# Message-row pipeline deepened from two groups ahead to three, with the PSUM and SBUF buffers rearranged to make room

A Trainium2 kernel in raw Bass, reviewed for correctness before it was run.

## The reference

~~~python
import numpy as np
import jax
import jax.numpy as jnp
def _softmax(x, axis=-1):
    return jax.nn.softmax(x, axis=axis)
def _gelu(x):
    return jax.nn.gelu(x, approximate=True)
def _silu(x):
    return jax.nn.silu(x)
def _sigmoid(x):
    return jax.nn.sigmoid(x)
def _layernorm(x, axis=-1, eps=1e-05):
    m = jnp.mean(x, axis=axis, keepdims=True)
    v = jnp.var(x, axis=axis, keepdims=True)
    return (x - m) / jnp.sqrt(v + eps)
def _scatter_add(tgt, idx, src, axis=0):
    return tgt.at[idx].add(src)
def _segment_sum(src, seg, n):
    return jax.ops.segment_sum(src, seg, n)
kernel_name = 'mk_gnn_ffn_d2_gnn_r32_84ba40'
def setup_inputs(seed: int=0):
    np.random.seed(seed)
    _w = jnp.asarray
    def _rec_inputs():
        import jax
        import jax.numpy as jnp
        _gk = jax.random.key(seed)
        x = -0.0002117 + 1 * jax.random.normal(jax.random.fold_in(_gk, 1), (3125, 256), jnp.float32)
        src = jax.random.randint(jax.random.fold_in(_gk, 2), (50000,), 0, 3125, jnp.int32)
        dst = jax.random.randint(jax.random.fold_in(_gk, 3), (50000,), 0, 3125, jnp.int32)
        _o = jnp.argsort(dst, stable=True)
        src = src[_o]
        dst = dst[_o]
        edge_attr_3 = -1.09012e-05 + 0.99985 * jax.random.normal(jax.random.fold_in(_gk, 12), (50000, 3), jnp.float32)
        edge_weight = jax.random.uniform(jax.random.fold_in(_gk, 14), (50000,), jnp.float32, 0.0, 1)
        return (x, src, dst, edge_attr_3, edge_weight)
    x, src, dst, edge_attr_3, edge_weight = _rec_inputs()
    def _L0_gnn_setup():
        import jax, jax.numpy as jnp
        import numpy as np
        N_NODES = 3125
        key = jax.random.key(seed)
        k = jax.random.split(key, 7)
        N, E, F_IN, F_OUT = (N_NODES, 100000, 256, 256)
        stdv = 1.0 / np.sqrt(F_OUT)
        return {'x': jax.random.normal(k[0], (N, F_IN), dtype=jnp.float32), 'edge_row': jax.random.randint(k[1], (E,), 0, N, dtype=jnp.int32), 'edge_col': jax.random.randint(k[2], (E,), 0, N, dtype=jnp.int32), 'edge_val': jax.random.uniform(k[3], (E,), dtype=jnp.float32), 'weight': jax.random.uniform(k[4], (F_IN, F_OUT), dtype=jnp.float32, minval=-stdv, maxval=stdv), 'learnable_diag': 0.01 * jax.random.normal(k[5], (F_IN,), dtype=jnp.float32), 'bias': jax.random.uniform(k[6], (F_OUT,), dtype=jnp.float32, minval=-stdv, maxval=stdv)}
    _L0_gnn_all = _L0_gnn_setup()
    _L0_gnn_in = {k: v for k, v in _L0_gnn_all.items() if k in ('weight', 'learnable_diag', 'bias')}
    del _L0_gnn_all
    def _L0_ffn_setup():
        import jax, jax.numpy as jnp
        import numpy as np
        B, S, H, F, E, K = (8, 128, 256, 512, 16, 2)
        EPS = 1e-05
        key = jax.random.key(seed)
        ks = jax.random.split(key, 9)
        sc = 0.02
        return {'x': jax.random.normal(ks[0], (B, S, H), dtype=jnp.float32), 'gate_w': jax.random.normal(ks[1], (H, E), dtype=jnp.float32) * sc, 'gate_b': jnp.zeros((E,), dtype=jnp.float32), 'w1': jax.random.normal(ks[2], (E, H, F), dtype=jnp.float32) * sc, 'b1': jnp.zeros((E, F), dtype=jnp.float32), 'w2': jax.random.normal(ks[3], (E, F, H), dtype=jnp.float32) * sc, 'b2': jnp.zeros((E, H), dtype=jnp.float32), 'gamma': jnp.ones((H,), dtype=jnp.float32), 'beta': jnp.zeros((H,), dtype=jnp.float32)}
    _L0_ffn_all = _L0_ffn_setup()
    _L0_ffn_in = {k: v for k, v in _L0_ffn_all.items() if k in ('gate_w', 'gate_b', 'w1', 'b1', 'w2', 'b2', 'gamma', 'beta')}
    del _L0_ffn_all
    def _L1_gnn_setup():
        import jax, jax.numpy as jnp
        import numpy as np
        N = 50000
        E = 12500
        IN = 256
        H = 8
        D = 32
        EF = 3
        key = jax.random.key(seed)
        ks = jax.random.split(key, 8)
        x = jax.random.normal(ks[0], (N, IN), dtype=jnp.float32)
        edge_index = jax.random.randint(ks[1], (2, E), 0, N, dtype=jnp.int64)
        edge_attr = jax.random.normal(ks[2], (E, EF), dtype=jnp.float32)
        W = jax.random.normal(ks[3], (H * D, IN), dtype=jnp.float32) * np.float32(np.sqrt(2.0 / (IN + H * D)))
        a_src = jax.random.normal(ks[4], (H, D), dtype=jnp.float32) * np.float32(np.sqrt(2.0 / (H + D)))
        a_dst = jax.random.normal(ks[5], (H, D), dtype=jnp.float32) * np.float32(np.sqrt(2.0 / (H + D)))
        edge_W = jax.random.normal(ks[6], (H * D, EF), dtype=jnp.float32) * np.float32(np.sqrt(2.0 / (EF + H * D)))
        edge_b = jnp.zeros((H * D,), dtype=jnp.float32)
        bias = jnp.zeros((H * D,), dtype=jnp.float32)
        return {'x': x, 'W': W, 'a_src': a_src, 'a_dst': a_dst, 'edge_W': edge_W, 'edge_b': edge_b, 'bias': bias, 'edge_attr': edge_attr, 'edge_index': edge_index}
    _L1_gnn_all = _L1_gnn_setup()
    _L1_gnn_in = {k: v for k, v in _L1_gnn_all.items() if k in ('W', 'a_src', 'a_dst', 'edge_W', 'edge_b', 'bias')}
    del _L1_gnn_all
    def _L1_ffn_setup():
        import jax, jax.numpy as jnp
        import numpy as np
        C = 256
        HID = 1024
        E = 8
        TEMP = 1.0
        key = jax.random.key(seed)
        ks = jax.random.split(key, 7)
        x = jax.random.normal(ks[0], (8, 512, C), dtype=jnp.float32)
        W1 = jax.random.normal(ks[1], (C, HID), dtype=jnp.float32) * 0.02
        b1 = jnp.zeros((HID,), dtype=jnp.float32)
        Wg = jax.random.normal(ks[2], (HID, E), dtype=jnp.float32) * 0.02
        bg = jnp.zeros((E,), dtype=jnp.float32)
        Wd = jax.random.normal(ks[3], (E, HID, C), dtype=jnp.float32) * 0.02
        bd = jnp.zeros((E, C), dtype=jnp.float32)
        return {'x': x, 'W1': W1, 'b1': b1, 'Wg': Wg, 'bg': bg, 'Wd': Wd, 'bd': bd}
    _L1_ffn_all = _L1_ffn_setup()
    _L1_ffn_in = {k: v for k, v in _L1_ffn_all.items() if k in ('W1', 'b1', 'Wg', 'bg', 'Wd', 'bd')}
    del _L1_ffn_all
    return {'x': x, 'src': src, 'dst': dst, 'edge_attr_3': edge_attr_3, 'edge_weight': edge_weight, 'L0_gnn_weight': _L0_gnn_in['weight'], 'L0_gnn_learnable_diag': _L0_gnn_in['learnable_diag'], 'L0_gnn_bias': _L0_gnn_in['bias'], 'L0_ffn_gate_w': _L0_ffn_in['gate_w'], 'L0_ffn_gate_b': _L0_ffn_in['gate_b'], 'L0_ffn_w1': _L0_ffn_in['w1'], 'L0_ffn_b1': _L0_ffn_in['b1'], 'L0_ffn_w2': _L0_ffn_in['w2'], 'L0_ffn_b2': _L0_ffn_in['b2'], 'L0_ffn_gamma': _L0_ffn_in['gamma'], 'L0_ffn_beta': _L0_ffn_in['beta'], 'L1_gnn_W': _L1_gnn_in['W'], 'L1_gnn_a_src': _L1_gnn_in['a_src'], 'L1_gnn_a_dst': _L1_gnn_in['a_dst'], 'L1_gnn_edge_W': _L1_gnn_in['edge_W'], 'L1_gnn_edge_b': _L1_gnn_in['edge_b'], 'L1_gnn_bias': _L1_gnn_in['bias'], 'L1_ffn_W1': _L1_ffn_in['W1'], 'L1_ffn_b1': _L1_ffn_in['b1'], 'L1_ffn_Wg': _L1_ffn_in['Wg'], 'L1_ffn_bg': _L1_ffn_in['bg'], 'L1_ffn_Wd': _L1_ffn_in['Wd'], 'L1_ffn_bd': _L1_ffn_in['bd']}
def reference(x, src, dst, edge_attr_3, edge_weight, L0_gnn_weight, L0_gnn_learnable_diag, L0_gnn_bias, L0_ffn_gate_w, L0_ffn_gate_b, L0_ffn_w1, L0_ffn_b1, L0_ffn_w2, L0_ffn_b2, L0_ffn_gamma, L0_ffn_beta, L1_gnn_W, L1_gnn_a_src, L1_gnn_a_dst, L1_gnn_edge_W, L1_gnn_edge_b, L1_gnn_bias, L1_ffn_W1, L1_ffn_b1, L1_ffn_Wg, L1_ffn_bg, L1_ffn_Wd, L1_ffn_bd):
    import jax
    import jax.numpy as jnp
    def _L0_gnn_ref(x, edge_row, edge_col, edge_val, weight, learnable_diag, bias):
        import jax, jax.numpy as jnp
        import numpy as np
        N_NODES = 3125
        gathered = edge_val[:, None] * x[edge_col]
        e1 = jax.ops.segment_sum(gathered, edge_row, num_segments=N_NODES)
        e2 = e1 * (learnable_diag + 1.0)
        e4 = x - e2
        out = e4 @ weight + bias
        return out
    def _L0_ffn_ref(x, gate_w, gate_b, w1, b1, w2, b2, gamma, beta):
        import jax, jax.numpy as jnp
        import numpy as np
        B, S, H, F, E, K = (8, 128, 256, 512, 16, 2)
        EPS = 1e-05
        gate_logits = x @ gate_w + gate_b
        topk_vals, topk_idx = jax.lax.top_k(gate_logits, K)
        topk_w = jax.nn.softmax(topk_vals, axis=-1)
        h = jax.nn.relu(jnp.einsum('bsh,ehf->bsef', x, w1) + b1)
        expert_out = jnp.einsum('bsef,efh->bseh', h, w2) + b2
        sel = jnp.take_along_axis(expert_out, topk_idx[:, :, :, None], axis=2)
        moe = jnp.sum(topk_w[..., None] * sel, axis=2)
        y = x + moe
        mu = jnp.mean(y, axis=-1, keepdims=True)
        var = jnp.var(y, axis=-1, keepdims=True)
        return (y - mu) / jnp.sqrt(var + EPS) * gamma + beta
    def _L1_gnn_ref(x, W, a_src, a_dst, edge_W, edge_b, bias, edge_attr, edge_index):
        import jax, jax.numpy as jnp
        import numpy as np
        N = 50000
        E = 12500
        IN = 256
        H = 8
        D = 32
        EF = 3
        n = x.shape[0]
        h = (x @ W.T).reshape(n, H, D)
        src, dst = (edge_index[0], edge_index[1])
        h_src = h[src]
        h_dst = h[dst]
        alpha = jnp.einsum('ehd,hd->eh', h_src, a_src) + jnp.einsum('ehd,hd->eh', h_dst, a_dst)
        enc = jax.nn.relu(edge_attr @ edge_W.T + edge_b).reshape(-1, H, D)
        alpha = alpha + jnp.sum(enc * h_dst, axis=-1)
        alpha = jnp.where(alpha >= 0, alpha, 0.2 * alpha)
        amax = jax.ops.segment_max(alpha, dst, num_segments=n)
        ex = jnp.exp(alpha - amax[dst])
        denom = jax.ops.segment_sum(ex, dst, num_segments=n)
        attn = ex / jnp.maximum(denom[dst], 1e-10)
        out = jax.ops.segment_sum(h_src * attn[..., None], dst, num_segments=n)
        return out.reshape(n, H * D) + bias
    def _L1_ffn_ref(x, W1, b1, Wg, bg, Wd, bd):
        import jax, jax.numpy as jnp
        import numpy as np
        C = 256
        HID = 1024
        E = 8
        TEMP = 1.0
        orig_shape = x.shape
        xf = x.reshape(-1, orig_shape[-1])
        H = jax.nn.gelu(xf @ W1 + b1, approximate=False)
        probs = jax.nn.softmax((H @ Wg + bg) / TEMP, axis=-1)
        assign = jnp.argmax(probs, axis=-1)
        out = jnp.zeros_like(xf)
        for e in range(Wd.shape[0]):
            y = H @ Wd[e] + bd[e]
            sel = (assign == e)[:, None]
            out = out + jnp.where(sel, probs[:, e:e + 1] * y, 0.0)
        return out.reshape(orig_shape)
    edge_index = jnp.stack([src, dst])
    x = x + _L0_gnn_ref(_layernorm(x, axis=-1), src, dst, edge_weight, L0_gnn_weight, L0_gnn_learnable_diag, L0_gnn_bias)
    x = x + _L0_ffn_ref(_layernorm(x, axis=-1)[None], L0_ffn_gate_w, L0_ffn_gate_b, L0_ffn_w1, L0_ffn_b1, L0_ffn_w2, L0_ffn_b2, L0_ffn_gamma, L0_ffn_beta)[0]
    x = x + _L1_gnn_ref(_layernorm(x, axis=-1), L1_gnn_W, L1_gnn_a_src, L1_gnn_a_dst, L1_gnn_edge_W, L1_gnn_edge_b, L1_gnn_bias, edge_attr_3, edge_index)
    x = x + _L1_ffn_ref(_layernorm(x, axis=-1)[None], L1_ffn_W1, L1_ffn_b1, L1_ffn_Wg, L1_ffn_bg, L1_ffn_Wd, L1_ffn_bd)[0]
    return x
_drawn_inputs = setup_inputs
def setup_inputs(seed=0):
    import zlib
    import numpy as np
    out = dict(_drawn_inputs(seed))
    spreads = {'L0_ffn_gate_b': (0.0, 0.317),
     'L0_ffn_b1': (0.0, 0.8),
     'L0_ffn_b2': (0.0, 0.297),
     'L0_ffn_gamma': (1.0, 0.2),
     'L0_ffn_beta': (0.0, 0.1),
     'L1_gnn_edge_b': (0.0, 0.371),
     'L1_gnn_bias': (0.0, 0.1),
     'L1_ffn_b1': (0.0, 0.8),
     'L1_ffn_bg': (0.0, 0.8),
     'L1_ffn_bd': (0.0, 0.8)}
    factors = {'L0_gnn_learnable_diag': 6.414, 'L1_ffn_W1': 7.327, 'L1_ffn_Wg': 7.704, 'L1_ffn_Wd': 8.0}
    for name, (base, spread) in spreads.items():
        noise = np.random.default_rng([zlib.crc32(name.encode()), seed]).standard_normal(out[name].shape)
        drawn = base * np.exp(spread * noise) if base else spread * noise
        out[name] = jnp.asarray(drawn.astype(out[name].dtype))
    for name, factor in factors.items():
        out[name] = (out[name] * factor).astype(out[name].dtype)
    return out
~~~

## The kernel before

This version passed the check below.

Parts that the change does not touch are left out, as marked.

~~~python
import concourse.bass as bass
from concourse import mybir
from concourse.alu_op_type import AluOpType as ALU
from contextlib import ExitStack, contextmanager
F32 = mybir.dt.float32
I32 = mybir.dt.int32
BF16 = mybir.dt.bfloat16
ACT = mybir.ActivationFunctionType
AX = mybir.AxisListType.X
P = 128
N = 3125
C = 256
KC = C // P
NT = (N + P - 1) // P
NPAD = NT * P
E = 50000
EP, EJ = 125, 400
G = 4
GE = G * P
NG = (E + NT * (GE - 1)) // GE
H, D = 8, 32
E0, F0 = 16, 512
# ... lines 23 to 26 left out
EPS = 1e-5
RW = C + 4
DUMP = E + GE
BG = 4
NB = (NG + BG - 1) // BG
BC = BG * G
ET = 2 * G * P + P
ZROW = NPAD
BIG = 2.0 ** 100
class Chain:
    def __init__(self, eng, sem):
        self.eng, self.sem, self.base, self.n = eng, sem, 0, 0
    def __call__(self, ins):
        self.n += 1
        ins.then_inc(self.sem, 1)
        self.eng.wait_ge(self.sem, self.base + self.n)
    def turn(self, i, per):
        self.start, self.per = (self.base + self.n if not hasattr(self, "start") else self.start), per
        self.base, self.n = self.start + i * per, 0
# ... lines 46 to 49 left out
class Pool_:
    def __init__(self, nc, ctx, tag):
        self.nc, self.ctx, self.tag = nc, ctx, tag
    def sb(self, name, shape, dt=F32):
        return self.ctx.enter_context(self.nc.sbuf_tensor(f"{self.tag}_{name}", shape, dt))
    def ps(self, name, shape, dt=F32):
        return self.ctx.enter_context(self.nc.psum_tensor(f"{self.tag}_{name}", shape, dt))
    def sem(self, name):
        sem = self.nc.alloc_semaphore(f"{self.tag}_{name}")
# ... lines 59 to 77 left out
def constants(nc, a, cst):
    ip = cst["ip"]
    s_pool, s_chain = a.sem("pool"), a.sem("chain")
    with nc.Block() as block:
        @block.gpsimd
        def _(pool):
            nc.gpsimd.iota(cst["iota"][:], pattern=[[1, P]], base=0, channel_multiplier=0,
                           allow_small_or_imprecise_dtypes=True).then_inc(s_pool, 1)
            nc.gpsimd.iota(ip[:], pattern=[[0, 1]], base=0, channel_multiplier=1,
                           allow_small_or_imprecise_dtypes=True).then_inc(s_pool, 1)
        @block.vector
        def _(dve):
# ... lines 90 to 95 left out
def window_columns(link, V, cst, total_ps, w, wide):
    K = NT
# ... lines 98 to 122 left out
def plan_edges(nc, a, A, cst, ek, rec1, tab1, mtab, mask, seen, buckets, starts, gbs, ewz, x, s_x, mean, scale, unsorted, dump):
    K = NT
# ... lines 125 to 146 left out
    with nc.Block() as block:
        @block.scalar
        def _(act):
            nc.scalar.dma_start(wn[:], A["L1_gnn_edge_W"].rearrange("(o p) c -> p o c", p=P)).then_inc(s_wn, 16)
            nc.scalar.dma_start(enc[3:4, :], A["L1_gnn_edge_b"].unsqueeze(0)).then_inc(s_bias, 16)
            act.wait_ge(s_turned, 1)
            nc.scalar.copy(enc[0:3, :], turned[0:3, 0:C]).then_inc(s_enc, 1)
            act.wait_ge(s_src, 16)
            nc.scalar.copy(rec1[:EP, :, 0], src[:EP]).then_inc(s_of, 1)
            act.wait_ge(s_dst, 16)
            nc.scalar.copy(rec1[:EP, :, 1], dst[:EP]).then_inc(s_of, 1)
            act.wait_ge(s_in, 32)
            nc.scalar.copy(rec1[:EP, :, 2:5], attr[:EP]).then_inc(s_of, 1)
            nc.scalar.copy(rec1[:EP, :, 6], ew[:EP]).then_inc(s_of, 1)
            act.wait_ge(s_edge, 3)
            act.wait_ge(s_keys, 1)
# ... lines 163 to 180 left out
        def _(pool):
# ... lines 182 to 184 left out
            nc.gpsimd.iota(dump[:].rearrange("p a q -> p (a q)"), pattern=[[P, 3 * BG * G]], base=DUMP, channel_multiplier=1,
                           allow_small_or_imprecise_dtypes=True).then_inc(s_none, 1)
            nc.gpsimd.iota(edge[:], pattern=[[-2, K]], base=1, channel_multiplier=0,
                           allow_small_or_imprecise_dtypes=True).then_inc(s_edge, 1)
            pool.wait_ge(s_edge, 1)
            nc.gpsimd.tensor_scalar(edge[:], edge[:], 0.5, None, ALU.mult).then_inc(s_edge, 1)
# ... lines 191 to 251 left out
        def _(pe):
# ... lines 253 to 257 left out
            nc.tensor.matmul(below_ps[:, 0:K], cst["lower"][:EP, :], count[:EP, 0, :], start=True, stop=True)
            nc.tensor.matmul(total_ps[0][:, 0:K], cst["ones"][:EP, :], count[:EP, 0, :], start=True, stop=True).then_inc(s_sums, 1)
            for k in range(K):
                pe.wait_ge(s_seen, k + 1)
# ... lines 262 to 265 left out
            pe.wait_ge(s_enc, 1)
            nc.tensor.matmul(turned[0:1, C:C + 1], cst["ones"][:EP, 0:1], falls[:EP], start=True, stop=True).then_inc(s_fell, 1)
            pe.wait_ge(s_count, 2)
            nc.tensor.matmul(total_ps[1][:, 0:K], cst["ones"][:EP, :], count[:EP, 1, :], start=True, stop=True).then_inc(s_sums, 1)
            for k in range(2):
                pe.wait_ge(s_wide, k + 1)
# ... lines 272 to 304 left out
def order_edges(nc, a, cst, rec, table, mask, seen, unsorted):
# ... lines 306 to 316 left out
    with nc.Block() as block:
        @block.vector
        def _(dve):
            with guarded(dve, only_if):
                link, V = Chain(dve, s_chain), nc.vector
                for d, (shift, K) in enumerate(digits):
# ... lines 323 to 348 left out
                    for s2 in range(2):
                        V.tensor_copy(ix[s2][:EP], pos[:EP, s2 * B:s2 * B + B]).then_inc(s_full[s2], 1)
                        V.tensor_copy(rw[s2][:EP], rec[:EP, s2 * B:s2 * B + B, :]).then_inc(s_full[s2], 1)
                    with dve.Fori(1, turns) as i:
                        for s2 in range(2):
                            dve.wait_ge(s_free[s2], i * (16 * B) + done)
                            V.tensor_copy(ix[s2][:EP], pos[:EP, bass.ds(i * (2 * B) + s2 * B, B)]).then_inc(s_full[s2], 1)
                            V.tensor_copy(rw[s2][:EP], rec[:EP, bass.ds(i * (2 * B) + s2 * B, B), :]).then_inc(s_full[s2], 1)
        @block.tensor
        def _(pe):
            with guarded(pe, only_if):
                for d, (shift, K) in enumerate(digits):
                    pe.wait_ge(s_count, d + 1)
                    nc.tensor.matmul(below_ps[:, 0:K], cst["lower"][:EP, :], count[:EP, 0:K], start=True, stop=True)
                    nc.tensor.matmul(total_ps[:, 0:K], cst["ones"][:EP, :], count[:EP, 0:K], start=True, stop=True).then_inc(s_sums, 1)
        @block.gpsimd
        def _(pool):
            with guarded(pool, only_if):
                for d in range(len(digits)):
                    with pool.Fori(0, turns) as i:
                        for s in range(2):
                            pool.wait_ge(s_full[s], (i + 1) * 2 + d * turns * 2)
                            pool.sem_inc(s_begin, 1)
                            for b in range(B):
                                nc.gpsimd.indirect_dma_start(
                                    table, bass.IndirectOffsetOnAxis(ap=ix[s][:EP, b:b + 1], axis=0),
                                    rw[s][:EP, b, :], None).then_inc(s_free[s], 16)
                    for s in range(2):
                        pool.wait_ge(s_free[s], (d + 1) * turns * 16 * B)
        @block.sync
        def _(sp):
            with guarded(sp, only_if):
                for d in range(len(digits)):
                    for s in range(2):
                        sp.wait_ge(s_free[s], (d + 1) * turns * 16 * B)
                    if d + 1 < len(digits):
                        sp.dma_start(rec[:EP], table[0:E].rearrange("(p j) r -> p j r", p=EP)).then_inc(s_back, 16)
                        sp.wait_ge(s_back, 16 * (d + 1))
def message_rows(nc, a, A, cst, n, tab1, starts, buckets, gbs, dump, mtab, etab, segtab, ix1, penn, wts, s_w1, s_wts,
                 x, mean, scale, agg):
    H8 = H
    RO, RL, ES, SR = 4, 7, 8, 3 * BG
    RS, late = RO + RL, E0 // 2
    (home, starti), (nhome, nbucket), (hgb, gb) = starts, buckets, gbs
    sorted1 = a.sb("sorted1", [P, SR, G * 8])
    et = [a.sb(f"et{s}", [P, ET], BF16) for s in range(ES)]
    hott = [a.sb(f"hott{s}", [P, G, P]) for s in range(2)]
    rw = [a.sb(f"rw{s}", [P, G, RW])[:] for s in range(RO)]
    lent = wts["w1"][:, late:].rearrange("p e k f -> p (e k f)")[:, 0:RL * G * RW]
    rw += [lent.rearrange("p (s q r) -> p s q r", s=RL, r=RW)[:, s] for s in range(RL)]
    ix, low = a.sb("ix", [P, NG, G], I32), a.sb("low", [P, BG, G])
    fields, left = [a.sb(f"fields{s}", [P, BC, PF], BF16) for s in range(2)], a.sb("left", [P, BC, 3])
    rcb = [a.sb(f"rcb{s}", [P, BC, 32], BF16) for s in range(2)]
    prep = a.sb("prep", [P, BC, H8], BF16)
    shift, spot = a.sb("shift", [P, NT]), a.sb("spot", [P, 2])
    same, seg = a.sb("same", [P, P + 1]), [a.sb(f"seg{s}", [P, 2, P], BF16) for s in range(2)]
    isend, lines = a.sb("isend", [P, P], BF16), a.sb("lines", [P, P], BF16)
    p_hot = [a.ps(f"p_hot{s}", [P, 2 * G * P], BF16) for s in range(2)]
    p_m = [a.ps(f"p_m{s}", [P, G, C]) for s in range(2)]
    p_line, p_end = a.ps("p_line", [P, 2 * G * P], BF16), a.ps("p_end", [P, 512])
    p_cnt = p_end[:, P:P + BC]
    (s_chain, s_ix, s_hot, s_turned, s_hott, s_eth, s_mm, s_rw, s_id, s_go, s_fields, s_rcb, s_rct, s_place, s_prep,
     s_line, s_seg, s_back, s_isend, s_cnt, s_penn, s_clear, s_lines) = (a.sem(m) for m in (
         "chain", "ix", "hot", "turned", "hott", "eth", "mm", "rw", "id", "go", "fields", "rcb", "rct", "place", "prep",
         "line", "seg", "back", "isend", "cnt", "penn", "clear", "lines"))
    s_shift, s_n, s_agg, s_here, s_sum, s_took, s_bias = (
        a.sem(m) for m in ("shift", "n", "agg", "here", "sum", "took", "bias"))
    s_rows = [a.sem(f"rows{s}") for s in range(RS)]
    s_tile, s_free = [a.sem(f"tile{s}") for s in range(8)], [a.sem(f"free{s}") for s in range(RS)]
    s_store, s_segst = [a.sem(f"store{s}") for s in range(ES)], [a.sem(f"segst{s}") for s in range(2)]
    rows = sorted1[:].rearrange("p g (q r) -> p g q r", r=8)
    def groups(t):
        return range(t * BG, min(t * BG + BG, NG))
    def flat(t):
        at = groups(t)
        return sorted1[:, at[0] % SR:at[0] % SR + len(at), :].rearrange("p g (q r) -> p (g q) r", r=8)
    def landed(eng):
        for s in range(RS):
            eng.wait_ge(s_free[s], 16 * G * ((NG - s + RS - 1) // RS))
    with nc.Block() as block:
        @block.sync
        def _(sp):
# ... lines 431 to 439 left out
            def store(g):
                sp.wait_ge(s_eth, g + 1)
                sp.dma_start(etab[g], et[g % ES][:]).then_inc(s_store[g % ES], 16)
            def store_seg(t):
                w = len(groups(t)) * G * H8
                sp.wait_ge(s_seg, t + 1)
                sp.dma_start(segtab[t, 0:w], seg[t % 2][0:w]).then_inc(s_segst[t % 2], 16)
            def load_sums(g):
# ... lines 448 to 450 left out
                elif g == 0:
                    landed(sp)
                sp.dma_start(rw[g % RS][:].rearrange("p q r -> p (q r)"),
                             mtab[bass.ds(at, GE), :].rearrange("(p q) r -> p (q r)", p=P)).then_inc(s_rows[g % RS], 16)
            for g in range(9):
                load(g)
            for g in range(NG):
# ... lines 458 to 462 left out
                if g % 6 == 5 and g // 6 < late:
                    e = g // 6
                    sp.dma_start(wts["w1"][:, e], A["L0_ffn_w1"][e].rearrange("(k p) f -> p k f", p=P)).then_inc(s_w1, 16)
            small_weights(sp, A, wts, s_wts)
            store_seg(NB - 1)
# ... lines 468 to 470 left out
            for e in range(late, E0):
                sp.dma_start(wts["w1"][:, e], A["L0_ffn_w1"][e].rearrange("(k p) f -> p k f", p=P)).then_inc(s_w1, 16)
            for k in range(ES):
                sp.wait_ge(s_store[k], 16 * ((NG - k + ES - 1) // ES))
            for k in range(2):
                sp.wait_ge(s_segst[k], 16 * ((NB - k + 1) // 2))
        @block.vector
        def _(dve):
            link, V = Chain(dve, s_chain), nc.vector
            def records(t):
# ... lines 481 to 492 left out
                V.tensor_tensor(ix[:, gs[0]:gs[-1] + 1, :], part, spare, ALU.add).then_inc(s_ix, 1)
            def attributes(t):
                gs, f = groups(t), fields[t % 2]
                at, w = slice(gs[0] % SR, gs[0] % SR + len(gs)), len(gs) * G
# ... lines 497 to 508 left out
                link(V.tensor_scalar(ix1[:, gs[0]:gs[-1] + 1, :], part, spot[:, 0:1], None, ALU.add))
            def hots(g):
                if g >= ES:
                    dve.wait_ge(s_store[g % ES], 16 * (g // ES))
                    dve.wait_ge(s_cnt, (g - ES) // BG + 1)
                V.tensor_tensor(et[g % ES][:, 0:G * P].rearrange("p (q d) -> p q d", q=G), bc(cst["iota"][:], 1, G),
                                bc(rows[:, g % SR, :, 1], 2, P), ALU.is_equal).then_inc(s_hot, 1)
            def messages(g):
                dve.wait_ge(s_mm, g + 1)
                if g >= RS:
                    dve.wait_ge(s_free[g % RS], 16 * G * (g // RS))
                V.tensor_tensor(rw[g % RS][:, :, 0:C], p_m[g % 2][:], bc(rows[:, g % SR, :, 6], 2, C), ALU.mult).then_inc(s_rw, 1)
            def segments(t):
                w = len(groups(t)) * G * H8
# ... lines 523 to 529 left out
            def counts(t):
                w = len(groups(t)) * G
                dve.wait_ge(s_cnt, t + 1)
                V.tensor_scalar(penn[:, t * BC:t * BC + w], p_cnt[:, 0:w], -1.0, BIG, ALU.add, ALU.mult).then_inc(s_penn, 1)
            def own_rows():
                V.tensor_tensor(shift[:], mean[:], scale[:], ALU.mult).then_inc(s_shift, 1)
                for i in range(0, NT, 2):
                    V.tensor_scalar(n[:, i, :], x[:, i, :], mean[:, i:i + 1], scale[:, i:i + 1], ALU.add, ALU.mult).then_inc(s_n, 1)
            def homes(g):
                dve.wait_ge(s_rows[g % RS], 16 * (g // RS + 1))
                link(V.tensor_scalar(low[:, g % 2], rw[g % RS][:, :, C], nhome[:, g:g + 1], None, ALU.add))
                if g >= 2:
                    dve.wait_ge(s_sum, g - 1)
                V.tensor_tensor(hott[g % 2][:], bc(cst["iota"][:], 1, G), bc(low[:, g % 2], 2, P),
                                ALU.is_equal).then_inc(s_here, 1)
            def take(g):
                b = dve.value_load(hgb[0:1, g:g + 1], min_val=0, max_val=NT - 1)
                to = agg[:, bass.ds(b, 1), :].rearrange("p a c -> p (a c)")
                dve.wait_ge(s_sum, g + 1)
                V.tensor_tensor(to, to, p_m[g % 2][:, 0, :], ALU.add).then_inc(s_took, 1)
                dve.wait_ge(s_took, g + 1)
            def bias(i):
                if i == 0:
                    dve.wait_ge(s_wts, 16 * SMALL)
                V.tensor_tensor(x[:, i, :], x[:, i, :], wts["bi"][:], ALU.add).then_inc(s_bias, 1)
            own_rows()
            for s in range(RS):
                link(V.memset(rw[s][:, :, C:RW], 0.0))
            for s in range(2):
                V.memset(rcb[s][:], 0.0).then_inc(s_clear, 1)
            link(V.memset(same[:], 0.0))
            link(V.tensor_scalar(spot[:, 0:1], cst["ip"][:], float(ZROW), None, ALU.add))
            link(V.tensor_scalar(spot[:, 1:2], spot[:, 0:1], -1.0, None, ALU.mult))
            records(0)
            attributes(0)
            hots(0)
            hots(1)
            for g in range(NG):
                t = g // BG
                if g + 2 < NG:
                    if (g + 2) % BG == 0:
                        records(t + 1)
                    hots(g + 2)
                messages(g)
                if g % BG == 2 and t + 1 < NB:
                    attributes(t + 1)
                if g % BG == 1:
                    segments(t)
                if g % BG == 3 or g == NG - 1:
                    counts(t)
            dve.wait_ge(s_agg, 1)
            homes(0)
            for g in range(NG):
                if g + 1 < NG:
                    homes(g + 1)
                take(g)
                if 0 <= g - 4 < NT:
                    bias(g - 4)
        @block.tensor
        def _(pe):
            T = nc.tensor
            def turn(g):
                t, k, to = g // BG, g % BG, p_hot[g % 2]
                pe.wait_ge(s_rcb, t + 1)
                pe.wait_ge(s_hot, g + 1)
                if g >= 2:
                    pe.wait_ge(s_eth, g - 1)
                T.transpose(to[:, G * P:(G + 1) * P], rcb[t % 2][:, k * G:(k + 1) * G, :].rearrange("p q f -> p (q f)"),
                            cst["identb"][:]).then_inc(s_rct, 1)
                for q in range(G):
                    last = T.transpose(to[:, q * P:(q + 1) * P], et[g % ES][:, q * P:(q + 1) * P], cst["identb"][:])
                last.then_inc(s_turned, 1)
            def products(g):
                b = pe.value_load(gb[0:1, g:g + 1], min_val=0, max_val=NT - 1)
                node = n[:, bass.ds(b, 1), :].rearrange("p a c -> p (a c)")
                pe.wait_ge(s_hott, g + 1)
                if g >= 2:
                    pe.wait_ge(s_rw, g - 1)
                for q in range(G):
                    last = T.matmul(p_m[g % 2][:, q, :], hott[g % 2][:, q, :], node, start=True, stop=True)
                last.then_inc(s_mm, 1)
            def turn_places(t):
                w = len(groups(t)) * G * H8
                pe.wait_ge(s_prep, t + 1)
                if t:
                    pe.wait_ge(s_lines, t)
                T.transpose(p_line[0:w, 0:P], prep[:].rearrange("p c h -> p (c h)")[:, 0:w], cst["identb"][:]).then_inc(s_line, 1)
            def turn_ends(t):
                w = len(groups(t)) * G * H8
                pe.wait_ge(s_seg, t + 1)
                if t:
                    pe.wait_ge(s_penn, t)
                T.matmul(p_end[:, 0:w], seg[t % 2][0:w, 1, :], cst["identb"][0:w, 0:w], start=True, stop=True).then_inc(s_back, 1)
            def count(t):
                gs = groups(t)
                pe.wait_ge(s_isend, t + 1)
                for g in gs:
                    for q in range(G):
                        c = (g - gs[0]) * G + q
                        last = T.matmul(p_cnt[:, c:c + 1], et[g % ES][:, q * P:(q + 1) * P], isend[:, c * H8:c * H8 + 1],
                                        start=True, stop=True)
                last.then_inc(s_cnt, 1)
            def sums(g):
                pe.wait_ge(s_rows[g % RS], 16 * (g // RS + 1))
                pe.wait_ge(s_here, g + 1)
                if g >= 2:
                    pe.wait_ge(s_took, g - 1)
                else:
                    pe.wait_ge(s_rw, NG)
                for q in range(G):
                    last = T.matmul(p_m[g % 2][:, 0, :], hott[g % 2][:, q, :], rw[g % RS][:, q, 0:C],
                                    start=(q == 0), stop=(q == G - 1))
                last.then_inc(s_sum, 1)
            turn(0)
            turn(1)
            pe.wait_ge(s_n, NT)
            for g in range(NG):
                t = g // BG
                products(g)
                if g + 2 < NG:
                    turn(g + 2)
                if g % BG == 0:
                    turn_places(t)
                if g % BG == 1:
                    turn_ends(t)
                if g % BG == 3 or g == NG - 1:
                    count(t)
            for g in range(NG):
                sums(g)
        @block.scalar
        def _(act):
            S = nc.scalar
            def copy_turned(g):
                act.wait_ge(s_turned, g + 1)
                if g >= 2:
                    act.wait_ge(s_mm, g - 1)
                S.copy(hott[g % 2][:].rearrange("p q d -> p (q d)"), p_hot[g % 2][:, 0:G * P]).then_inc(s_hott, 1)
                if g >= ES:
                    act.wait_ge(s_store[g % ES], 16 * (g // ES))
                S.copy(et[g % ES][:, G * P:ET], p_hot[g % 2][:, 0:(G + 1) * P]).then_inc(s_eth, 1)
            def replicate(t):
                w = len(groups(t)) * G
                if t == 0:
                    act.wait_ge(s_clear, 2)
                act.wait_ge(s_place, t + 1)
                if t:
                    act.wait_ge(s_line, t)
                S.copy(prep[:, 0:w, :], bc(flat(t)[:, :, 1], 2, H8)).then_inc(s_prep, 1)
                act.wait_ge(s_fields, t + 1)
                if t >= 2:
                    act.wait_ge(s_rct, BG * (t - 1))
                S.copy(rcb[t % 2][:, 0:w, 0:3 * PF].rearrange("p c (i f) -> p c i f", f=PF),
                       bc(fields[t % 2][:, 0:w, :], 2, 3)).then_inc(s_rcb, 1)
            def ids(g):
                if g % BG == 0:
                    act.wait_ge(s_place, g // BG + 1)
                if g >= RS:
                    act.wait_ge(s_free[g % RS], 16 * G * (g // RS))
                S.copy(rw[g % RS][:, :, C:C + 1], rows[:, g % SR, :, 0:1]).then_inc(s_id, 1)
            def copy_places(t):
                w = len(groups(t)) * G * H8
                act.wait_ge(s_line, t + 1)
                if t:
                    act.wait_ge(s_seg, t)
                S.copy(lines[0:w], p_line[0:w, 0:P]).then_inc(s_lines, 1)
            def copy_ends(t):
                w = len(groups(t)) * G * H8
                act.wait_ge(s_back, t + 1)
                if t:
                    act.wait_ge(s_cnt, t)
                S.copy(isend[:, 0:w], p_end[:, 0:w]).then_inc(s_isend, 1)
            act.wait_ge(s_shift, 1)
            for i in range(1, NT, 2):
                S.activation(n[:, i, :], x[:, i, :], ACT.Identity, bias=shift[:, i:i + 1],
                             scale=scale[:, i:i + 1]).then_inc(s_n, 1)
            replicate(0)
            copy_turned(0)
            copy_turned(1)
            for g in range(NG):
                ids(g)
                if (g + 2) % BG == 0 and g + 2 < NG:
                    replicate((g + 2) // BG)
                if g + 2 < NG:
                    copy_turned(g + 2)
                if g % BG == 0:
                    copy_places(g // BG)
                if g % BG == 2 or (g == NG - 1 and g % BG < 2):
                    copy_ends(g // BG)
        @block.gpsimd
        def _(pool):
            nc.gpsimd.memset(agg[:], 0.0).then_inc(s_agg, 1)
            for g in range(NG):
                pool.wait_ge(s_ix, g // BG + 1)
                pool.wait_ge(s_id, g + 1)
                pool.wait_ge(s_rw, g + 1)
                pool.sem_inc(s_go, 1)
                for q in range(G):
                    nc.gpsimd.indirect_dma_start(
                        mtab, bass.IndirectOffsetOnAxis(ap=ix[:, g, q:q + 1], axis=0),
                        rw[g % RS][:, q, :], None).then_inc(s_free[g % RS], 16)
            landed(pool)
TB = 5
TURNS = NT // TB
HW = H * (D + 1)
HR = C + H
HN = C + H
HP = C + 2 * H
PF = 10
def row_broadcast(sp, to, vec, sem):
    sp.dma_start(to, vec.unsqueeze(0).broadcast_to([P] + list(vec.shape))).then_inc(sem, 16)
SMALL = 9
def small_weights(sp, A, wts, sem):
# ... lines 742 to 745 left out
    row_broadcast(sp, wts["bg"][:], A["L0_ffn_gate_b"], sem)
    sp.dma_start(wts["b1"][0:E0 * FC0], A["L0_ffn_b1"].rearrange("e (f p) -> (e f) p", p=P)).then_inc(sem, 16)
    row_broadcast(sp, wts["ga"][:], A["L0_ffn_gamma"], sem)
    row_broadcast(sp, wts["be"][:], A["L0_ffn_beta"], sem)
# ... lines 750 to 780 left out
def nodes0(nc, a, cst, wts, s_wts, x, n, agg, ntab, logits):
# ... lines 782 to 790 left out
    AHEAD, BEHIND = 2, 8
    with nc.Block() as block:
# ... lines 793 to 841 left out
        def _(pe):
            T = nc.tensor
            def turn(i):
                pe.wait_ge(s_xs, i + 1)
                if i >= 2:
# ... lines 847 to 875 left out
            pe.wait_ge(s_wts, 16 * SMALL)
            T.transpose(p_b[:, 0:E0 * FC0], wts["b1"][0:E0 * FC0, :], cst["ident"][0:E0 * FC0, 0:E0 * FC0]).then_inc(s_b, 1)
            turn(0)
            for i in range(NT + BEHIND):
# ... lines 880 to 888 left out
        def _(act):
            S = nc.scalar
            def copy_turned(i):
                act.wait_ge(s_t, i + 1)
                if i >= 2:
                    act.wait_ge(s_o, i - 1)
                S.copy(xt[i % 2][:], p_t[i % 2][:, 0:C]).then_inc(s_xt, 1)
            def copy_gate(i):
                act.wait_ge(s_g, i + 1)
                if i >= 2:
                    act.wait_ge(s_l, i - 1)
                S.copy(xg[i % 2][:], p_g[i % 2][:, 0:C]).then_inc(s_xg, 1)
            act.wait_ge(s_b, 1)
            S.copy(wts["b1t"][:].rearrange("p e f -> p (e f)"), p_b[:, 0:E0 * FC0]).then_inc(s_b1, 1)
            for i in range(NT + BEHIND):
                if i < NT:
# ... lines 905 to 948 left out
def route(nc, a, cst, keys, ranks, K, S, experts, gather_at, scatter_at, first_load=None):
    J = ranks * NT
# ... lines 951 to 958 left out
    JP = 5
    PARTS = J // JP
# ... lines 961 to 964 left out
    with nc.Block() as block:
        @block.gpsimd
        def _(pool):
            nc.gpsimd.iota(column[:], pattern=[[1, J]], base=0, channel_multiplier=0,
                           allow_small_or_imprecise_dtypes=True).then_inc(s_pool, 1)
            nc.gpsimd.iota(spare[:], pattern=[[P, S]], base=ranks * NPAD, channel_multiplier=1,
                           allow_small_or_imprecise_dtypes=True).then_inc(s_pool, 1)
        @block.sync
        def _(sp):
# ... lines 974 to 1024 left out
        def _(pe):
            pe.wait_ge(s_count, 1)
            nc.tensor.matmul(below_ps[:, 0:K], cst["lower"][:], count[:], start=True, stop=True)
            nc.tensor.matmul(total_ps[:, 0:K], cst["ones"][:], count[:], start=True, stop=True).then_inc(s_sums, 1)
            for i in range(PARTS):
                pe.wait_ge(s_hot, i + 1)
# ... lines 1031 to 1034 left out
def run_experts(nc, a, cst, tiles, count, experts, gather_at, scatter_at, rows_table, w1, b1t, FC, w2, b2, func, ytable,
                ready):
    RS = 3
    two, slots = range(2), range(RS)
    HB = (FC * P + 511) // 512
# ... lines 1040 to 1050 left out
    with nc.Block() as block:
# ... lines 1052 to 1077 left out
        def _(dve):
            V = nc.vector
            def expert(t):
                return dve.value_load(experts[0:1, t:t + 1], min_val=0, max_val=count - 1)
            def first_weights(t, e):
                if t:
                    dve.wait_ge(s_hidden, t)
                V.tensor_copy(own1[:], w1[:, bass.ds(e, 1)].rearrange("p a k f -> p (a k) f")).then_inc(s_own1, 1)
                if t >= 2:
                    dve.wait_ge(s_ht, t - 1)
# ... lines 1088 to 1115 left out
        def _(pe):
            T = nc.tensor
            def turn(t):
                pe.wait_ge(s_rows[t % RS], 16 * (t // RS + 1))
                if t >= 2:
# ... lines 1121 to 1155 left out
        def _(act):
            S = nc.scalar
            def copy_rows(t):
                act.wait_ge(s_turned, t + 1)
                if t >= 2:
                    act.wait_ge(s_hidden, t - 1)
                S.copy(xt[t % 2][:], turned[t % 2][:, 0:C]).then_inc(s_xt, 1)
            def units(t):
                act.wait_ge(s_hidden, t + 1)
# ... lines 1165 to 1178 left out
def nodes1(nc, a, cst, A, wts, s_wts, x, n_table, ytable, wt, hparts, hdram, acc):
# ... lines 1180 to 1195 left out
    with nc.Block() as block:
# ... lines 1197 to 1275 left out
        def _(pe):
            T = nc.tensor
            def turn(i):
                pe.wait_ge(s_n, i + 1)
                if i >= 2:
# ... lines 1281 to 1306 left out
        def _(act):
            S = nc.scalar
            def copy_turned(i):
                act.wait_ge(s_t, i + 1)
                if i >= 2:
                    act.wait_ge(s_o, i - 1)
                S.copy(xt[i % 2][:], p_t[i % 2][:, 0:C]).then_inc(s_xt, 1)
            def take(i):
                act.wait_ge(s_o, i + 1)
                if i >= 4:
                    act.wait_ge(s_out[i % 4], 16 * (i // 4))
                    act.wait_ge(s_rest, i - 3)
                S.copy(row[i % 4][:], p_o[i % 2][:, 0:HP]).then_inc(s_row, 1)
                act.wait_ge(s_row, i + 1)
                S.copy(hparts[:, i, 0, :], row[i % 4][:, 0:HN]).then_inc(s_first, 1)
            def second(i):
                act.wait_ge(s_rest, i + 1)
                S.copy(hparts[:, i, 1, :], rest[i % TB][:]).then_inc(s_second, 1)
            def third(i):
                act.wait_ge(s_left, i + 1)
                S.copy(hparts[:, i, 2, :], rest[i % TB][:]).then_inc(s_third, 1)
            act.wait_ge(s_pw, 1)
            S.copy(w[:, :, H:H + C], p_w[:]).then_inc(s_w, 1)
            norm.root(act, S, 0)
            norm.root(act, S, 1)
# ... lines 1332 to 1347 left out
        def _(pool):
            G_ = nc.gpsimd
# ... lines 1350 to 1363 left out
def ffn0(nc, cst, A, wts, s_w1, x, ntab, logits, wt):
    ytab = nc.dram_tensor("ytab0", (2 * NPAD + S0 * P, C), F32, kind="Internal").ap()
# ... lines 1366 to 1382 left out
def ffn1(nc, cst, x, ntab, out, front):
    ytab = nc.dram_tensor("ytab1", (NPAD + S1 * P, C), F32, kind="Internal").ap()
# ... lines 1385 to 1397 left out
def finish(nc, a, x, ytab, wt, out):
# ... lines 1399 to 1401 left out
    with nc.Block() as block:
# ... lines 1403 to 1413 left out
        def _(dve):
            V = nc.vector
# ... lines 1416 to 1420 left out
CT = 4
CTURNS = (NT + CT - 1) // CT
def hidden1(nc, a, cst, A, x, acc, n, ntab, front):
    w1, w2, b1t, b2b, logits, s_w2 = (front[m] for m in ("w1", "w2", "b1t", "b2b", "logits", "s_w2"))
    two = range(2)
    HS = 4
# ... lines 1427 to 1441 left out
    with nc.Block() as block:
        @block.sync
        def _(sp):
            sp.dma_start(flat[:], A["L1_ffn_b1"].rearrange("(f p) -> f p", p=P)).then_inc(s_in, 16)
            sp.dma_start(w1[:], A["L1_ffn_W1"].rearrange("(k p) f -> p k f", p=P)).then_inc(s_in, 16)
            sp.dma_start(wg[:], A["L1_ffn_Wg"].rearrange("(k p) e -> p k e", p=P)).then_inc(s_in, 16)
            row_broadcast(sp, bg[:], A["L1_ffn_bg"], s_in)
# ... lines 1449 to 1483 left out
        def _(pe):
            T = nc.tensor
            def turn(i):
                pe.wait_ge(s_n, i + 1)
                if i >= 2:
# ... lines 1489 to 1530 left out
        def _(act):
            S = nc.scalar
            def copy_turned(i):
                c, b = i // CT, i % CT
                act.wait_ge(s_t, i + 1)
                if c >= 2 and b == 0:
                    act.wait_ge(s_h, (c - 1) * FC1)
                S.copy(xt[c % 2][:, :, b * P:(b + 1) * P], p_t[i % 2][:, 0:C].rearrange("p (k m) -> p k m", k=KC)).then_inc(s_xt, 1)
            def units(j):
                c, f = j // FC1, j % FC1
# ... lines 1541 to 1544 left out
            def flips(c):
                act.wait_ge(s_g, (c + 1) * FC1)
                if c >= 2:
                    act.wait_ge(s_l, c - 1)
                S.copy(flip[c % 2][:, 0:wide(c)], p_g[0:E1, 0:wide(c)]).then_inc(s_flip, 1)
            act.wait_ge(s_b1, 1)
            S.copy(b1t[:, 0, :], p_l[:, 0:FC1]).then_inc(s_bt, 1)
            act.wait_ge(s_bt, 1)
            norm.root(act, S, 0)
# ... lines 1554 to 1572 left out
def attention(nc, a, cst, etab, segtab, ewz, ix1, penn, gb, keep, hparts, hdram, acc):
    RS, SE = 12, 10
    two = range(2)
    LAG = 7
# ... lines 1577 to 1608 left out
    with nc.Block() as block:
# ... lines 1610 to 1635 left out
        def _(pe):
            T = nc.tensor
# ... lines 1638 to 1645 left out
            def destinations(g):
# ... lines 1647 to 1654 left out
                return node
            def offsets(g, node):
                if g >= BG:
                    pe.wait_ge(s_al, g // BG)
# ... lines 1659 to 1716 left out
        def _(act):
            S = nc.scalar
# ... lines 1719 to 1731 left out
            def widen(g):
                act.wait_ge(s_hz[g % SE], 16 * (g // SE + 1))
                if g >= 2:
                    act.wait_ge(s_acc, g - 1)
                S.copy(hot[g % 2][:], hz[g % SE][:, 0:G * P].rearrange("p (q d) -> p q d", q=G)).then_inc(s_wide, 1)
            def copy_back(t):
                w = len(groups(t)) * G * H
                act.wait_ge(s_back, t + 1)
                S.copy(back[:, 0:w], p_back[:, 0:w]).then_inc(s_backc, 1)
            def falls(t):
                act.wait_ge(s_new, t + 1)
                S.activation(fall[t % 2][:], fall[t % 2][:], ACT.Exp).then_inc(s_fall, 1)
            def keep_total(g):
                b = act.value_load(gb[0:1, g:g + 1], min_val=0, max_val=NT - 1)
                act.wait_ge(s_add, g + 1)
                if g:
                    act.wait_ge(s_kept, g)
                S.copy(acc[:, bass.ds(b, 1), :].rearrange("p a c -> p (a c)"), total[g % 2][:]).then_inc(s_kept, 1)
            def exponents(t):
                w = len(groups(t)) * G
# ... lines 1752 to 1871 left out
def build(nc, A, out):
    spent.clear()
    with ExitStack() as ctx:
# ... lines 1875 to 1883 left out
        tab1 = nc.dram_tensor("tab1", (E + GE, 8), F32, kind="Internal").ap()
        mtab = nc.dram_tensor("mtab", (DUMP + 3 * BG * GE, RW), F32, kind="Internal").ap()
        ntab = nc.dram_tensor("ntab", (NPAD, C), F32, kind="Internal").ap()
        hdram = nc.dram_tensor("hdram", (NPAD + P, HR), F32, kind="Internal").ap()
        etab = nc.dram_tensor("etab", (NG, P, ET), BF16, kind="Internal").ap()
        segtab = nc.dram_tensor("segtab", (NB, P, 2, P), BF16, kind="Internal").ap()
# ... lines 1890 to 1944 left out
_INS = ['x', 'src', 'dst', 'edge_attr_3', 'edge_weight', 'L0_gnn_weight', 'L0_gnn_learnable_diag', 'L0_gnn_bias',
# ... lines 1946 to 1948 left out
_OUT = ((N, C), 'float32')
def kernel(**inputs):
# ... lines 1951 to 1955 left out
    for name in _INS:
        a = np.ascontiguousarray(inputs[name])
        arrays[f"in_{name}"] = a
        args[name] = nc.dram_tensor(f"in_{name}", a.shape, mybir.dt.from_np(a.dtype), kind="ExternalInput").ap()
    out = nc.dram_tensor("out_dram", _OUT[0], F32, kind="ExternalOutput").ap()
# ... lines 1961 to 1964 left out
~~~

## The change

The change lets the one-hot, transpose and copy stages of `message_rows` run three groups ahead of the products instead of two, so that the tensor, scalar and vector engines wait less on each other. A third `p_hot` bank is obtained by moving `p_line` into unused columns of the `p_end` bank as a bf16 view. The third `hott` buffer is borrowed from the late half of `wts["w1"]`, behind the seven lent `rw` slots. `attributes(t + 1)` moves next to `records(t + 1)`, so that `replicate` finds its fields one group earlier.

~~~diff
--- before.py
+++ after.py
@@ -387,27 +387,28 @@
 def message_rows(nc, a, A, cst, n, tab1, starts, buckets, gbs, dump, mtab, etab, segtab, ix1, penn, wts, s_w1, s_wts,
                  x, mean, scale, agg):
     H8 = H
     RO, RL, ES, SR = 4, 7, 8, 3 * BG
-    RS, late = RO + RL, E0 // 2
+    RS, late, AHEAD = RO + RL, E0 // 2, 3
     (home, starti), (nhome, nbucket), (hgb, gb) = starts, buckets, gbs
     sorted1 = a.sb("sorted1", [P, SR, G * 8])
     et = [a.sb(f"et{s}", [P, ET], BF16) for s in range(ES)]
-    hott = [a.sb(f"hott{s}", [P, G, P]) for s in range(2)]
     rw = [a.sb(f"rw{s}", [P, G, RW])[:] for s in range(RO)]
-    lent = wts["w1"][:, late:].rearrange("p e k f -> p (e k f)")[:, 0:RL * G * RW]
-    rw += [lent.rearrange("p (s q r) -> p s q r", s=RL, r=RW)[:, s] for s in range(RL)]
+    lent = wts["w1"][:, late:].rearrange("p e k f -> p (e k f)")
+    hott = [a.sb(f"hott{s}", [P, G, P])[:] for s in range(2)]
+    hott.append(lent[:, RL * G * RW:RL * G * RW + G * P].rearrange("p (q d) -> p q d", q=G))
+    rw += [lent[:, 0:RL * G * RW].rearrange("p (s q r) -> p s q r", s=RL, r=RW)[:, s] for s in range(RL)]
     ix, low = a.sb("ix", [P, NG, G], I32), a.sb("low", [P, BG, G])
     fields, left = [a.sb(f"fields{s}", [P, BC, PF], BF16) for s in range(2)], a.sb("left", [P, BC, 3])
     rcb = [a.sb(f"rcb{s}", [P, BC, 32], BF16) for s in range(2)]
     prep = a.sb("prep", [P, BC, H8], BF16)
     shift, spot = a.sb("shift", [P, NT]), a.sb("spot", [P, 2])
     same, seg = a.sb("same", [P, P + 1]), [a.sb(f"seg{s}", [P, 2, P], BF16) for s in range(2)]
     isend, lines = a.sb("isend", [P, P], BF16), a.sb("lines", [P, P], BF16)
-    p_hot = [a.ps(f"p_hot{s}", [P, 2 * G * P], BF16) for s in range(2)]
+    p_hot = [a.ps(f"p_hot{s}", [P, 2 * G * P], BF16) for s in range(AHEAD)]
     p_m = [a.ps(f"p_m{s}", [P, G, C]) for s in range(2)]
-    p_line, p_end = a.ps("p_line", [P, 2 * G * P], BF16), a.ps("p_end", [P, 512])
-    p_cnt = p_end[:, P:P + BC]
+    p_end = a.ps("p_end", [P, 512])
+    p_cnt, p_line = p_end[:, P:P + BC], p_end[:, 2 * P:2 * P + P // 2].bitcast(BF16)
     (s_chain, s_ix, s_hot, s_turned, s_hott, s_eth, s_mm, s_rw, s_id, s_go, s_fields, s_rcb, s_rct, s_place, s_prep,
      s_line, s_seg, s_back, s_isend, s_cnt, s_penn, s_clear, s_lines) = (a.sem(m) for m in (
          "chain", "ix", "hot", "turned", "hott", "eth", "mm", "rw", "id", "go", "fields", "rcb", "rct", "place", "prep",
          "line", "seg", "back", "isend", "cnt", "penn", "clear", "lines"))
@@ -561,19 +562,18 @@
             link(V.tensor_scalar(spot[:, 0:1], cst["ip"][:], float(ZROW), None, ALU.add))
             link(V.tensor_scalar(spot[:, 1:2], spot[:, 0:1], -1.0, None, ALU.mult))
             records(0)
             attributes(0)
-            hots(0)
-            hots(1)
+            for g in range(AHEAD):
+                hots(g)
             for g in range(NG):
                 t = g // BG
-                if g + 2 < NG:
-                    if (g + 2) % BG == 0:
+                if g + AHEAD < NG:
+                    if (g + AHEAD) % BG == 0:
                         records(t + 1)
-                    hots(g + 2)
+                        attributes(t + 1)
+                    hots(g + AHEAD)
                 messages(g)
-                if g % BG == 2 and t + 1 < NB:
-                    attributes(t + 1)
                 if g % BG == 1:
                     segments(t)
                 if g % BG == 3 or g == NG - 1:
                     counts(t)
@@ -588,13 +588,13 @@
         @block.tensor
         def _(pe):
             T = nc.tensor
             def turn(g):
-                t, k, to = g // BG, g % BG, p_hot[g % 2]
+                t, k, to = g // BG, g % BG, p_hot[g % AHEAD]
                 pe.wait_ge(s_rcb, t + 1)
                 pe.wait_ge(s_hot, g + 1)
-                if g >= 2:
-                    pe.wait_ge(s_eth, g - 1)
+                if g >= AHEAD:
+                    pe.wait_ge(s_eth, g - AHEAD + 1)
                 T.transpose(to[:, G * P:(G + 1) * P], rcb[t % 2][:, k * G:(k + 1) * G, :].rearrange("p q f -> p (q f)"),
                             cst["identb"][:]).then_inc(s_rct, 1)
                 for q in range(G):
                     last = T.transpose(to[:, q * P:(q + 1) * P], et[g % ES][:, q * P:(q + 1) * P], cst["identb"][:])
@@ -605,9 +605,9 @@
                 pe.wait_ge(s_hott, g + 1)
                 if g >= 2:
                     pe.wait_ge(s_rw, g - 1)
                 for q in range(G):
-                    last = T.matmul(p_m[g % 2][:, q, :], hott[g % 2][:, q, :], node, start=True, stop=True)
+                    last = T.matmul(p_m[g % 2][:, q, :], hott[g % AHEAD][:, q, :], node, start=True, stop=True)
                 last.then_inc(s_mm, 1)
             def turn_places(t):
                 w = len(groups(t)) * G * H8
                 pe.wait_ge(s_prep, t + 1)
@@ -639,16 +639,16 @@
                 for q in range(G):
                     last = T.matmul(p_m[g % 2][:, 0, :], hott[g % 2][:, q, :], rw[g % RS][:, q, 0:C],
                                     start=(q == 0), stop=(q == G - 1))
                 last.then_inc(s_sum, 1)
-            turn(0)
-            turn(1)
+            for g in range(AHEAD):
+                turn(g)
             pe.wait_ge(s_n, NT)
             for g in range(NG):
                 t = g // BG
                 products(g)
-                if g + 2 < NG:
-                    turn(g + 2)
+                if g + AHEAD < NG:
+                    turn(g + AHEAD)
                 if g % BG == 0:
                     turn_places(t)
                 if g % BG == 1:
                     turn_ends(t)
@@ -660,14 +660,14 @@
         def _(act):
             S = nc.scalar
             def copy_turned(g):
                 act.wait_ge(s_turned, g + 1)
-                if g >= 2:
-                    act.wait_ge(s_mm, g - 1)
-                S.copy(hott[g % 2][:].rearrange("p q d -> p (q d)"), p_hot[g % 2][:, 0:G * P]).then_inc(s_hott, 1)
+                if g >= AHEAD:
+                    act.wait_ge(s_mm, g - AHEAD + 1)
+                S.copy(hott[g % AHEAD].rearrange("p q d -> p (q d)"), p_hot[g % AHEAD][:, 0:G * P]).then_inc(s_hott, 1)
                 if g >= ES:
                     act.wait_ge(s_store[g % ES], 16 * (g // ES))
-                S.copy(et[g % ES][:, G * P:ET], p_hot[g % 2][:, 0:(G + 1) * P]).then_inc(s_eth, 1)
+                S.copy(et[g % ES][:, G * P:ET], p_hot[g % AHEAD][:, 0:(G + 1) * P]).then_inc(s_eth, 1)
             def replicate(t):
                 w = len(groups(t)) * G
                 if t == 0:
                     act.wait_ge(s_clear, 2)
@@ -702,16 +702,16 @@
             for i in range(1, NT, 2):
                 S.activation(n[:, i, :], x[:, i, :], ACT.Identity, bias=shift[:, i:i + 1],
                              scale=scale[:, i:i + 1]).then_inc(s_n, 1)
             replicate(0)
-            copy_turned(0)
-            copy_turned(1)
+            for g in range(AHEAD):
+                copy_turned(g)
             for g in range(NG):
                 ids(g)
-                if (g + 2) % BG == 0 and g + 2 < NG:
-                    replicate((g + 2) // BG)
-                if g + 2 < NG:
-                    copy_turned(g + 2)
+                if (g + AHEAD) % BG == 0 and g + AHEAD < NG:
+                    replicate((g + AHEAD) // BG)
+                if g + AHEAD < NG:
+                    copy_turned(g + AHEAD)
                 if g % BG == 0:
                     copy_places(g // BG)
                 if g % BG == 2 or (g == NG - 1 and g % BG < 2):
                     copy_ends(g // BG)
~~~

## The check

The check is the build for the chip, then a run in the instruction-level simulator with its race detector on. The run must end, and the outputs must be finite and agree with the reference within bounds. The ways it can end:

A. it passes
B. a data race: two accesses to the same memory (SBUF, PSUM or DRAM) that nothing orders, a PSUM bank conflict among them
C. a semaphore race: a wait that different increments can meet, or an increment or clear that is not ordered with a wait and can change what the wait sees
D. deadlock or hang: instructions wait on each other for ever, whether the build finds the cycle, the simulator stops, or the run times out
E. NaN or inf turns up in an output or on the way
F. wrong values: finite, but they differ from the reference by more than the check allows
G. a read of memory that was never written or still holds another tile's data, or an access out of bounds
H. the build refuses the kernel: no space, an operand or instruction that the hardware rules do not allow, or a check of the builder such as low-precision accumulation
I. the chip stops the program with an error

## The review, before the run

Sizes: `NG` = 62775 // 512 = 122, `NB` = 31, and the last batch (t = 30) holds only groups 120 and 121.

**Space.** PSUM holds three `p_hot` banks, two `p_m` of two banks each, and one `p_end`: eight in all, as before. The lent half of `w1` has 8·2·512 = 8192 floats. The `rw` slots use 7·4·260 = 7280 and `hott[2]` ends at 7792, so it fits and overlaps no slot. The early `w1` loads touch only e < 8. The late loads follow the sums phase, which comes after every product on PE; the exact wait is in lines left out.

**p_hot and hott rings.** `turn(g)` waits `s_eth` ≥ g−2, so `copy_turned(g-3)` has read that bank. `copy_turned(g)` waits `s_mm` ≥ g−2, so `products(g-3)` has read that `hott`. In the sums phase `homes` writes `hott[g % 2]` after DVE waited `s_mm` = NG in `messages(NG-1)`. Safe.

**Batch work.** `records` and `attributes` now run at g = 4t+1 for batches 1 to 30, and `replicate` uses the same condition. `records(0); attributes(0)` already ran back to back before. `replicate(t+1)` needs `s_line` ≥ t+1 from PE trip 4t, and `s_rct` ≥ 4t from `turn(4t-1)`, issued at PE trip 4t−4. `hots(4t+4)` needs `count(t-1)` from PE trip 4t−1. Tracing these waits gives no cycle.

**dtype and written bits.** `p_line` is 64 fp32 columns seen as 128 bf16 columns, so the transpose keeps its dtype and stays aligned. Every matmul in `p_end` is `start=True, stop=True`, so a cleared bit loses no partial sum.

**The p_end bank deserves the least trust.** It now has three PE writers (`turn_places`, `turn_ends`, `count`) and three readers: ACT `copy_places`, ACT `copy_ends` and DVE `counts`. The Trainium skill's PSUM page says that two engines must be kept apart per bank and quadrant, even at different columns.

- `copy_places(t)` before `turn_ends(t)`: through `lines`, `segments(t)` and `s_seg`.
- `copy_ends(t)` before `count(t)`: `s_isend`.
- `counts(t)` before `turn_ends(t+1)`: `pe.wait_ge(s_penn, t)`.
- `counts(t-1)` before `turn_places(t)`: no direct wait. `turn_places` waits only for `s_prep` and `s_lines`, which sufficed while `p_line` had its own bank.

For most batches the last pair is ordered by accident. At PE trip 4t, `turn(4t+3)` precedes `turn_places(t)` and waits for `hots(4t+3)`, which DVE issues after `counts(t-1)`.

At t = 30 that turn would be group 123. `if g + AHEAD < NG` skips it. What remains before `turn_places(30)`:

- `products(120)` waits `s_rw` ≥ 119, which is `messages(118)`; `counts(29)` comes after `messages(119)`.
- `s_hott` ≥ 121 and `s_prep` ≥ 31 lead back to DVE trip 117.
- `s_lines` ≥ 30 leads back to ACT trip 116.

None of these follows `counts(29)`. PE's transpose into `p_line` and DVE's read of `p_cnt` are therefore unordered in one bank, and so is ACT's `copy_places(30)` against that read. `messages(119)` can also be held by `s_free` while PE goes on, so the two can run in either order.

The bytes are disjoint (columns 128–143 against 256–319), so values should survive in a simulator that does not model the collision. A checker that orders accesses by bank should report it; one that compares bytes or actual overlap in time could let it through. The cure is `pe.wait_ge(s_penn, t)` in `turn_places`.

Chances: A 0.33, B 0.55, C 0.02, D 0.03, E 0.01, F 0.02, G 0.01, H 0.02, I 0.01.

Forecast: B

## The result

The version failed with a data race.

~~~text
PsumBankConflict: PSUM bank conflict (core 0): DVE READ(msgs_p_end) and the earlier PE WRITE(msgs_p_end) both use PSUM bank 7, partitions 0-31, and nothing orders them: the earlier instruction is PE instruction #1670 and engine DVE is only synchronized with PE instructions through #1665. Two engines may not access one 2048-byte PSUM bank within the same 32-partition quadrant at the same time, reads included and whether or not their bytes overlap (here partitions 0-63 on PE and 0-127 on DVE): the bank is one single-ported RAM per partition and the hardware does not arbitrate. On trn2 the NEFF runs to completion and NRT reports TRAINIUM_NC_ERROR_TYPE_PSUM_COLLISION (NRT_EXEC_COMPLETED_WITH_ERR, code 1004), a colliding read can return corrupted data and a colliding Activation or DVE write is mostly dropped; measured for every pairing of a PE write, an Activation read or write and a DVE read or write in one block, clean across quadrants and across banks. Order the two with a semaphore wait, or put them on different banks. (neuron-cc's scheduler fences such pairs, in a pass concourse does not run; Tile serializes the accesses to each PSUM bank.)
Prior Instruction I-14455 :  PE Matmult wait:S[msgs_lines]>=30 out=[dt.bfloat16@msgs_p_end_set+512:[[1024, 64], [1, 128]]] in=[dt.bfloat16@top_identb_set:[[128, 128], [1, 128]], dt.bfloat16@msgs_prep_set:[[128, 128], [1, 64]]] start_tensor_calc=True stop_tensor_calc=True is_transpose=True tile_size=(128, 64) tile_position=(0, 0)  update:S[msgs_line]++1
Current Instruction I-7402 : DVE TensorScalarPtr wait:S[msgs_cnt]>=30 out=[dt.float32@top_penn_set+464:[[488, 128], [1, 16]]] in=[dt.float32@msgs_p_end_set+128:[[512, 128], [1, 16]], -1, 1267650600228229400000000000000] op0=AluOpType.add reverse0=False op1=AluOpType.mult reverse1=False apply_transpose=False is_tensor_scalar_addr=False is_scalar_tensor_tensor=False is_tensor_tensor_scan=False negate_second_output=False  update:S[msgs_penn]++1
~~~

## The repair

A later version passed the same check. Against the failing version:

~~~diff
--- before.py
+++ after.py
@@ -607,18 +607,19 @@
                     pe.wait_ge(s_rw, g - 1)
                 for q in range(G):
                     last = T.matmul(p_m[g % 2][:, q, :], hott[g % AHEAD][:, q, :], node, start=True, stop=True)
                 last.then_inc(s_mm, 1)
             def turn_places(t):
                 w = len(groups(t)) * G * H8
                 pe.wait_ge(s_prep, t + 1)
                 if t:
                     pe.wait_ge(s_lines, t)
+                    pe.wait_ge(s_penn, t)
                 T.transpose(p_line[0:w, 0:P], prep[:].rearrange("p c h -> p (c h)")[:, 0:w], cst["identb"][:]).then_inc(s_line, 1)
             def turn_ends(t):
                 w = len(groups(t)) * G * H8
                 pe.wait_ge(s_seg, t + 1)
                 if t:
                     pe.wait_ge(s_penn, t)
                 T.matmul(p_end[:, 0:w], seg[t % 2][0:w, 1, :], cst["identb"][0:w, 0:w], start=True, stop=True).then_inc(s_back, 1)
             def count(t):
                 gs = groups(t)
~~~

## Why

The fault comes from moving `p_line` into the bank of `p_end` without giving its writer a wait on that bank's DVE reader. The change made `p_cnt, p_line = p_end[:, P:P + BC], p_end[:, 2 * P:2 * P + P // 2].bitcast(BF16)`. The bytes are disjoint, with `p_cnt` at fp32 columns 128 to 143 and `p_line` at 256 to 319, but both lie in the same 2 KiB bank.

From then on `turn_places(t)` on PE writes a bank that `counts(t-1)` on DVE reads. `turn_places` waits only for `s_prep` and `s_lines`. `turn_ends` writes the same bank and has `pe.wait_ge(s_penn, t)`. `turn_places` needed no such wait while `p_line` had its own bank.

The message names the pair exactly. The DVE instruction waits for `S[msgs_cnt]>=30` and writes `penn` at column 464 = 29·16, so it is `counts(29)`. The PE instruction waits for `S[msgs_lines]>=30` and writes 64 partitions from bf16 column 512, which is fp32 column 256. Batch 30 holds groups 120 and 121, and 2·4·8 = 64, so it is the transpose of `turn_places(30)`.

The order of code explains why this batch is exposed:

- On PE, trip 119 ends with `count(29)`. Trip 120 issues `products(120)`, which is four matmuls, and then `turn_places(30)`.
- On DVE, `counts(29)` follows `messages(119)` in trip 119.
- The DVE read waits for `count(29)` and for nothing later on PE. Being synchronized through #1665 and meeting #1670 fits four matmuls and one transpose after `count(29)`.
- In the other direction, `products(120)` waits for `s_rw` ≥ 119, which is `messages(118)`. The other waits before the transpose also lead to points before `counts(29)`.

For t from 1 to 29, `turn(4t+3)` stands between `products(4t)` and `turn_places(t)`. It waits for `hots(4t+3)`, which DVE issues in trip 4t, after `counts(t-1)` in trip 4t−1. At t = 30 that would be group 123, and `if g + AHEAD < NG` skips it because `NG` is 122. The ordering was incidental and ended with the pipeline's drain.

The repair is one line in `turn_places`: `pe.wait_ge(s_penn, t)`. `counts(t-1)` raises `s_penn` to t on its own `tensor_scalar`, so the transpose starts only after the read has finished, in every batch. This is a real order between the two accesses and therefore a cure. It also orders `copy_places(t)` after `counts(t-1)`, because that ACT read waits for `s_line` from the same transpose.

The third `p_hot` bank, the borrowed `hott[2]` and the moved `attributes(t + 1)` stay unchanged in the repair and are not at fault. A depth of two with the shared bank would leave the same gap, since `turn(122)` is skipped as well; this was not run.

The evidence does not show whether the two accesses would overlap in time on a chip. It also does not show whether the checker would have reported the ACT and DVE reads as a second conflict.

## On a chip

It can do harm on a chip, because the Trainium skill's PSUM page measures a TensorE write against a VectorE read in one bank and quadrant as a `PSUM_COLLISION` even at disjoint columns, with the run ending in status 1004 and the reader mostly getting wrong data. In the reported pair the damaged read would be `p_cnt` and so `penn` for batch 29. By that page the harm comes where the two accesses overlap in time or fall near the edge of the overlap; no chip run was made.

## The review in hindsight

The review was right, and it named the pair the tool reported: `turn_places(30)` on PE against `counts(29)` on DVE. The step that decided it was to list the writers and readers of the bank that `p_line` had joined and ask what orders the pairs among them, which gave "`counts(t-1)` before `turn_places(t)`: no direct wait."

It did not stop at the ordering that holds for most batches. It followed `turn(4t+3)` to the drain and found that group 123 does not exist, then checked each remaining wait with numbers. It also named the line that the repair adds.

It kept a large chance for a pass because it left open whether the checker orders accesses by bank, by bytes or by overlap in time. The message settles that: it reports two accesses to one bank and quadrant that "nothing orders", "whether or not their bytes overlap". No step of its argument about this fault was wrong.

## What to carry to other kernels

When a PSUM buffer is moved into a bank that other buffers use, list every access to that bank again and find what orders each pair from different engines, even when the columns are disjoint. A wait before one access of an engine, as in `turn_ends`, need not cover another access of the same engine, and waits that sufficed for a private bank may not order the new neighbours. Test an ordering that comes from a neighbouring pipeline stage in the last trips, where a guard such as `if g + AHEAD < NG` skips that stage.
